# A change to a kernel

A Trainium2 kernel in raw Bass. Each change is traced through the code before it is run; then its result is given, and at the end why.

## The kernel

This version passes the check below. Parts that the changes do not touch are left out, as marked.

~~~python
from contextlib import ExitStack
import concourse.bass as bass
import numpy as np
from concourse import mybir
F32 = mybir.dt.float32
ALU = mybir.AluOpType
ACT = mybir.ActivationFunctionType
AX = mybir.AxisListType
P = 128
S = 64
XY = S * S
C = 32
# ... lines 13 to 16 left out
QB = 4
# ... lines 18 to 55 left out
def fourier_operator(nc, barrier, ps, x, y_img, d, step0):
    ctx = ExitStack()
    sb = lambda n, s: ctx.enter_context(nc.sbuf_tensor("fno_" + n, s, F32))
    own = []
    def sem(n):
        own.append(ctx.enter_context(nc.semaphore(n)))
        return own[-1]
    V = sb("V", [P, NQ, XY])
    XS = sb("XS", [P, KY, KX // 2, 2, B])
# ... lines 65 to 70 left out
    ident = sb("ident", [P, P])
# ... lines 72 to 83 left out
    O = stage[:].rearrange("p (q k m) -> p q k m", q=NQ, k=KY)
    xs_flat = XS[:].rearrange("p k x s b -> p (k x s b)")
    T2 = [xs_flat[0:4 * KX, 768 * k:768 * (k + 1)].rearrange("p (k n) -> p k n", n=P) for k in range(2)]
    G = xs_flat[:, 3072:3072 + 1536].rearrange("p (x m) -> p x m", m=2 * KY)
# ... lines 88 to 109 left out
    def sync_program(sp):
        n = 0
        sp.dma_start(V0[0:B, 0, :], x).then_inc(s_x, 16)
        sp.dma_start(ident[:], d["ident"]).then_inc(s_x, 16)
        sp.wait_ge(s_zero, 1)
        sp.dma_start(V0[B:B + 3, 0, :], d["grid"]).then_inc(s_x, 16)
        for dst, src in ((fy, d["fy"]), (fx, d["fx"]), (ix, d["ix"]), (iy, d["iy"]), (lifts, d["lifts"]),
                         (lift, d["lift"]), (avg4, d["avg4"])):
            sp.dma_start(dst[:] if dst is not lifts else dst, src).then_inc(s_const, 16); n += 1
# ... lines 119 to 133 left out
        def v_rows(q0, q1):
# ... lines 135 to 137 left out
            sp.dma_start(V[QB + 3:C, q0:q1, :], d["zero"].unsqueeze(1).broadcast_to([C - QB - 3, n, XY])).then_inc(s_rows, 16)
# ... lines 139 to 154 left out
    def keep_clock(pe, bank, n):
        for _ in range(n):
            pe.matmul(ps[:, bank, :], ident[:], stage[:, 0:512], start=True, stop=True)
    def pe_forward(pe, n0, nq, source, first):
        def turn(t):
# ... lines 160 to 164 left out
            for j in range(4):
                piece = slice(512 * s + P * j, 512 * s + P * (j + 1))
                mm = pe.transpose(ps[:, t % 3, P * j:P * (j + 1)], source[:, q, piece], ident[:])
# ... lines 168 to 177 left out
        def turn_y1(q, g):
# ... lines 179 to 183 left out
            for j in range(4):
                mm = pe.transpose(ps[:, 5 + g, P * j:P * (j + 1)], Y1[:, 4 * g + j, :], ident[:])
# ... lines 186 to 209 left out
    def xs_copy(op, q, b, h, c, bank=5):
        src = ps[C * b:C * (b + 1), bank:bank + 3, 0:384].rearrange("p g (k m) -> p g k m", k=4)[:, :, :, 48 * c + 24 * h:48 * c + 24 * h + 24]
        r = 64 * h + 32 * c
        dst = XS[r:r + 32].rearrange("p (g k) x s b -> p g k (x s) b", g=3)[:, :, :, :, QB * q + b]
        return op(dst, src)
    def act_copy(dst, src):
        return nc.scalar.activation(dst, src, ACT.Copy)
    def act_forward(act, n0, nq, first):
        def ready(t):
            q, s = divmod(t, NSUB)
            v = V[:, q, 512 * s:512 * (s + 1)]
            act.activation(v, v, ACT.Relu, bias=shift, scale=scale).then_inc(s_v, 1)
# ... lines 222 to 263 left out
    def pe_lift(pe):
# ... lines 265 to 273 left out
        pe.transpose(ps[:, 3, 0:P], lift[:], ident[:]).then_inc(s_lift, 1)
# ... lines 275 to 297 left out
    def pe_mix(pe, m):
# ... lines 299 to 301 left out
        pe.transpose(ps[:, 0, 0:P], ident[:], ident[:])
# ... lines 303 to 312 left out
    def o_copy(op, k, b):
        src = ps[0:C, 4 * (k % 2):4 * (k % 2) + 4, 0:384].rearrange("p g (m q b) -> p g m q b", q=NQ, b=QB)[:, :, :, :, b]
        dst = O[C * b:C * (b + 1), :, k, :].rearrange("p q (g m) -> p g m q", g=4)
        return op(dst, src)
# ... lines 317 to 326 left out
    def pe_inverse(pe, m):
        def turn_o(q):
            if q:
                pe.wait_ge(s_g2, (m * NQ + q) * 4)
            for g in range(2):
                for j in range(3):
                    k = 6 * g + 2 * j
                    mm = pe.transpose(ps[0:4 * KX, g, P * j:P * (j + 1)], O[:, q, k:k + 2, :].rearrange("p k m -> p (k m)"), ident[:])
# ... lines 335 to 343 left out
        def turn_g(q):
            pe.wait_ge(s_g, (m * NQ + q) * 3 + 3)
            for g in range(4):
# ... lines 347 to 350 left out
                for j in range(4):
                    mm = pe.transpose(ps[0:8 * KY, g % 2, P * j:P * (j + 1)],
                                      G[:, 16 * g + 4 * j:16 * g + 4 * j + 4, :].rearrange("p x m -> p (x m)"), ident[:])
# ... lines 354 to 382 left out
    def dve_inverse(dve, m):
# ... lines 384 to 413 left out
        nc.vector.scalar_tensor_tensor(sq, dev, dev, var, ALU.mult, ALU.add).then_inc(s_bn, 1)
        dve.wait_ge(s_bnp, 2 * m + 2)
        nc.vector.tensor_scalar(agg[:, 4:5], ps[:, 1, 0:1], BN_EPS, None, ALU.add).then_inc(s_bn, 1)
# ... lines 417 to 421 left out
        nc.vector.tensor_tensor(agg[:, 7:8], ps[:, 0, 0:1], w_b, ALU.add).then_inc(s_scl, 1)
# ... lines 423 to 427 left out
    def act_inverse(act, m):
        def g(q):
            for g in range(3):
# ... lines 431 to 434 left out
                dst = G.rearrange("p x (k r) -> p k x r", r=2)[:, 4 * g:4 * g + 4]
                nc.scalar.activation(dst, src, ACT.Copy).then_inc(s_g, 1)
        def vw(q, s):
            t = q * NSUB + s
            act.wait_ge(s_st, m * 64 + t + 1)
            act.activation(V[:, q, 512 * s:512 * (s + 1)], ps[:, 4 + t % 4, :], ACT.Identity, bias=wb_col[:]).then_inc(s_vw, 1)
# ... lines 441 to 453 left out
    def tensor_program(pe):
# ... lines 455 to 459 left out
        with pe.Fori(0, L - 1) as l:
# ... lines 461 to 477 left out
    def scalar_program(act):
# ... lines 479 to 481 left out
        with act.Fori(0, L - 1) as l:
# ... lines 483 to 494 left out
        act.activation(qb[:, 1:2], ps[0:QB, 4, 0:1], ACT.Identity, bias=qb[:, 0:1]).then_inc(s_qc, 1)
        act.wait_ge(s_qc, 3)
        for t in range(NQ * NSUB):
            q, s = divmod(t, NSUB)
            act.wait_ge(s_q, t + 2)
            act.activation(V[0:QB, q, 512 * s:512 * (s + 1)], ps[0:QB, t % 4, :], ACT.Identity, bias=qb[:, 1:2]).then_inc(s_qv, 1)
    def vector_program(dve):
# ... lines 502 to 507 left out
        with dve.Fori(0, L - 1) as l:
# ... lines 509 to 526 left out
    return ctx, dict(sync=sync_program, tensor=tensor_program, scalar=scalar_program, vector=vector_program,
                     gpsimd=gpsimd_program), step0 + 3 * L, own
D = 64
T = 192
NP = 16
NC = 3
ROW = NC * D
# ... lines 534 to 537 left out
def signals(nc, ctx, tag, names):
    return [ctx.enter_context(nc.semaphore(f"{tag}_{n}")) for n in names]
def wait_apart(eng, m, *waits):
    waits = [(sem, eng.snap(value)) for sem, value in waits]
    eng.wait_ge(m.weights, 16)
    for sem, value in waits:
        eng.wait_ge(sem, value)
def pair(t, n, w=ROW):
    return t[:, bass.ds(n * w, w)]
def bcast(ap, w):
    return ap.unsqueeze(2).broadcast_to(list(ap.shape) + [w])
def rolled(m, s, nth, nprep, steps, before=lambda: None, values=None):
    def program(eng):
# ... lines 551 to 553 left out
        eng.wait_ge(m.ln.rstd, nth)
        with eng.Fori(0, NP // 2) as it:
            m.turn = it
            if values:
                for v in values(it):
                    eng.wait_ge(m.weights, v)
            for step in steps:
                for k in range(2):
                    step(eng, 2 * it + k, k)
    return program
def layer_norm(nc, m, j, eps=LN_EPS, src=None):
    s = m.ln
    src = m.H if src is None else src
    h3, xc3, sq3 = (t[:].rearrange("p (n d) -> p n d", d=D) for t in (src, m.XC, m.SQ))
    def vector(dve):
        nc.vector.tensor_reduce(m.msum[:], h3, AX.X, ALU.add).then_inc(s.dve, 1)
# ... lines 570 to 574 left out
        nc.vector.tensor_reduce(m.ssq[:], sq3, AX.X, ALU.add).then_inc(s.dve, 1)
        dve.wait_ge(s.dve, 5 * j + 4)
        nc.vector.tensor_scalar(m.var[:], m.ssq[:], 1.0 / D, eps, ALU.mult, ALU.add).then_inc(s.dve, 1)
# ... lines 578 to 580 left out
    def gpsimd(pool):
        pool.wait_ge(s.dve, 5 * j + 5)
        pool.wait_ge(s.mhalf, 1)
        nc.gpsimd.tensor_tensor(m.rstd[:], m.var[:], m.mhalf[:], ALU.pow).then_inc(s.rstd, 1)
    return dict(vector=vector, scalar=scalar, gpsimd=gpsimd)
def attention(nc, ctx, work, m, d, nth):
    wb = m.weight
    sb = lambda n, s: work.enter_context(nc.sbuf_tensor("att_" + n, s, F32))
    s = Names()
    (s.prep, s.xn, s.turned, s.xt, s.proj, s.qk, s.v, s.scores, s.centred, s.probs, s.turnedp, s.pt,
     s.heads, s.ready, s.turnedo, s.ot, s.out, s.free) = signals(nc, ctx, "att", (
        "prep", "xn", "turned", "xt", "proj", "qk", "v", "scores", "centred", "probs", "turnedp", "pt",
        "heads", "ready", "turnedo", "ot", "out", "free"))
    ps, ident, H = m.ps, m.ident, m.H
    wqk = wb("wqk", [D + 1, 2 * D])
    wv = wb("wv", [D + 1, D + 2])
    wo = wb("wo", [D + 1, D])
    L2 = range(2)
    xn = [sb(f"xn{k}", [P, NC, D + 1]) for k in L2]
    xt = [sb(f"xt{k}", [D + 1, NC, P]) for k in L2]
# ... lines 601 to 612 left out
    def sync(sp):
        for dst, src in ((wqk, d["att_wqk"]), (wv, d["att_wv"]), (wo, d["att_wo"])):
            m.n_weights += 1
            sp.dma_start(dst[:], src).then_inc(m.weights, 16)
    def prep():
# ... lines 618 to 622 left out
        nc.vector.memset(m.junk[:], 0.0).then_inc(s.free, 2)
    def normalise(dve, n, k):
        dve.wait_ge(s.free, n + 1)
        nc.vector.tensor_tensor(xn[k][:, :, 0:D], pair(m.XC, n).rearrange("p (c d) -> p c d", d=D),
                                bcast(pair(m.rstd, n, NC), D), ALU.mult).then_inc(s.xn, 1)
    def turn_x(pe, n, k):
        pe.wait_ge(s.xn, n + 1)
        for c in range(NC):
            mm = pe.transpose(bank(k, 0)[0:D + 1, P * c:P * (c + 1)], xn[k][:, c, :], ident[:])
        mm.then_inc(s.turned, 1)
    def copy_xt(act, n, k):
        act.wait_ge(s.turned, n + 1)
        nc.scalar.activation(xt[k][:].rearrange("p c n -> p (c n)"), bank(k, 0)[0:D + 1, 0:NC * P], ACT.Copy).then_inc(s.xt, 1)
    def project(pe, n, k):
        pe.wait_ge(s.xt, n + 1)
        x = xt[k][:].rearrange("p c n -> p (c n)")
        for j in range(2):
            pe.matmul(bank(k, 1 + j)[0:D, 0:NC * P], wqk[:, D * j:D * (j + 1)], x, start=True, stop=True)
        for c in range(NC):
            mm = pe.matmul(bank(k, 3)[:, (D + 2) * c:(D + 2) * (c + 1)], xt[k][:, c, :], wv[:], start=True, stop=True)
# ... lines 643 to 647 left out
        src = bank(k, 3)[:, 0:(D + 2) * NC].rearrange("p (c e) -> p c e", c=NC)
# ... lines 649 to 660 left out
        src = ps[:, 4 * k:4 * k + 2, :].rearrange("p g (c t) -> p (g c) t", t=256)[:, 0:NC, 0:T]
# ... lines 662 to 669 left out
            mm = nc.scalar.activation(pr[k][h, :, :, h].rearrange("p c e t -> p (c e) t"),
                                      sc[k][h].rearrange("p c (e t) -> p (c e) t", t=D), ACT.Exp, scale=D ** -0.5)
        mm.then_inc(s.probs, 1)
    def turn_probs(pe, n, k):
        pe.wait_ge(s.probs, n + 1)
        for c in range(NC):
            for e in range(NC):
                mm = pe.transpose(bank(k, c)[:, P * e:P * (e + 1)], pr[k][:, c, e, :], ident[:])
        mm.then_inc(s.turnedp, 1)
    def copy_pt(dve, n, k):
        dve.wait_ge(s.turnedp, n + 1)
        nc.vector.tensor_copy(pt[k][:].rearrange("p c e t -> p c (e t)"), ps[:, 4 * k:4 * k + 3, 0:NC * P]).then_inc(s.pt, 1)
    def heads(pe, n, k):
        pe.wait_ge(s.pt, n + 1)
        pe.wait_ge(s.v, n + 1)
        for c in range(NC):
            for e in range(NC):
                mm = pe.matmul(bank(k, 3)[:, (D + 1) * c:(D + 1) * (c + 1)], pt[k][:, c, e, :], v[k][:, e, :],
                               start=(e == 0), stop=(e == NC - 1), skip_group_check=True)
        mm.then_inc(s.heads, 1)
    def divide(dve, n, k):
        src = bank(k, 3)[:, 0:(D + 1) * NC].rearrange("p (c e) -> p c e", c=NC)
        dve.wait_ge(s.heads, n + 1)
        nc.vector.reciprocal(rs[k][:, 0, :], src[:, :, D])
        nc.vector.tensor_tensor(rs[k][:, 1, :], mask[k][:, 0, :], mask[k][:, 1, :], ALU.mult).then_inc(s.ready, 1)
        dve.wait_ge(s.ready, 3 * n + 1)
        nc.vector.tensor_tensor(rs[k][:, 0, :], rs[k][:, 0, :], rs[k][:, 1, :], ALU.mult).then_inc(s.ready, 1)
        dve.wait_ge(s.ready, 3 * n + 2)
        nc.vector.tensor_tensor(o[k][:, :, 0:D], src[:, :, 0:D], bcast(rs[k][:, 0, :], D), ALU.mult).then_inc(s.ready, 1)
    def turn_out(pe, n, k):
        pe.wait_ge(s.ready, 3 * n + 3)
        for c in range(NC):
            mm = pe.transpose(bank(k, 0)[0:D + 1, P * c:P * (c + 1)], o[k][:, c, :], ident[:])
        mm.then_inc(s.turnedo, 1)
    def copy_ot(act, n, k):
        act.wait_ge(s.turnedo, n + 1)
        nc.scalar.activation(ot[k][:].rearrange("p c n -> p (c n)"), bank(k, 0)[0:D + 1, 0:NC * P], ACT.Copy).then_inc(s.ot, 1)
    def project_out(pe, n, k):
        pe.wait_ge(s.ot, n + 1)
        for c in range(NC):
            mm = pe.matmul(bank(k, 1)[:, D * c:D * (c + 1)], ot[k][:, c, :], wo[:], start=True, stop=True)
        mm.then_inc(s.out, 1)
    def add_out(dve, n, k):
        dve.wait_ge(s.out, n + 1)
        nc.vector.tensor_tensor(pair(H, n), pair(H, n), bank(k, 1)[:, 0:ROW], ALU.add).then_inc(s.free, 1)
    return dict(sync=sync,
                tensor=rolled(m, s, nth, NPREP, [turn_x, project, scores, turn_probs, heads, turn_out, project_out]),
                scalar=rolled(m, s, nth, NPREP, [copy_xt, copy_qk, exponent, copy_ot]),
                vector=rolled(m, s, nth, NPREP, [normalise, copy_v, centre, copy_pt, divide, add_out], prep))
def common(nc, ctx):
    sb = lambda n, s: ctx.enter_context(nc.sbuf_tensor(n, s, F32))
    m = Names()
# ... lines 722 to 728 stand in the diff
        assert len(shape) == 2 and used[0] + shape[1] <= WEIGHTS, name
        used[0] += shape[1]
        return arena[0:shape[0], used[0] - shape[1]:used[0]]
    m.weight = weight
    m.n_weights = 0
    m.weights = ctx.enter_context(nc.semaphore("token_weights"))
    m.ln = Names()
    (m.ln.dve, m.ln.square, m.ln.rstd, m.ln.mhalf, m.ln.twice) = signals(nc, ctx, "ln", (
        "dve", "square", "rstd", "mhalf", "twice"))
    return m
def slices(nc, ctx, work, m, d, nth):
    wb = m.weight
    sb = lambda n, s: work.enter_context(nc.sbuf_tensor("sl_" + n, s, F32))
    s = Names()
    (s.prep, s.wsl, s.wslc, s.wab, s.wabc, s.xn, s.turned, s.xt, s.logits, s.centred, s.expd, s.weights,
     s.z, s.zn, s.turnedw, s.wt, s.turnedz, s.zt, s.st, s.stc, s.qv, s.qvc, s.s, s.sd, s.probs, s.turnedp,
     s.pt, s.ow, s.own, s.out, s.free) = signals(nc, ctx, "sl", (
        "prep", "wsl", "wslc", "wab", "wabc", "xn", "turned", "xt", "logits", "centred", "expd", "weights",
        "z", "zn", "turnedw", "wt", "turnedz", "zt", "st", "stc", "qv", "qvc", "s", "sd", "probs",
        "turnedp", "pt", "ow", "own", "out", "free"))
    ps, ident, H = m.ps, m.ident, m.H
    HD, G, HP = 8, 64, 4
    wx = wb("wx", [D, HD * (D + 1)])
    ws = wb("ws", [D, G])
    rows = wb("rows", [D + 1, 2 * HD * G])
    wfx = wb("wfx", [D + 1, HD * D])
    wq, wk, wv = wb("wq", [D, D]), wb("wk", [D, D]), wb("wv", [D, D])
    wout = wb("wout", [D, HD * D])
    bout = wb("bout", [P, D])
    wsl = wb("wsl", [D + 1, HD * G])
    wqk = wb("wqk", [P, D])
    wvo = wb("wvo", [P, HP * D])
    L2 = range(2)
    xn = [sb(f"xn{k}", [P, NC, D + 1]) for k in L2]
    xt = [sb(f"xt{k}", [D + 1, NC, P]) for k in L2]
    top = [sb(f"top{k}", [P, NC * HD]) for k in L2]
    rec = [sb(f"rec{k}", [P, 2, NC * HD]) for k in L2]
    w = [sb(f"w{k}", [P, NC, HD * G]) for k in L2]
    wt = [sb(f"wt{k}", [P, NC, HP, P]) for k in L2]
    nz = [sb(f"nz{k}", [P, 2 * HP]) for k in L2]
    zn = [sb(f"zn{k}", [P, 2, HP, D + 1]) for k in L2]
    zt = [sb(f"zt{k}", [D + 1, 2, HP, P]) for k in L2]
    st = [sb(f"st{k}", [P, HP, 2, G]) for k in L2]
    qt = [sb(f"qt{k}", [P, HP, 2, G]) for k in L2]
    vo = [sb(f"vo{k}", [P, HP, 2, D + 1]) for k in L2]
    tops = [sb(f"tops{k}", [P, 8]) for k in L2]
    ss = [sb(f"ss{k}", [P, HP, 2, G]) for k in L2]
    pr = [sb(f"pr{k}", [P, HP, 2, P]) for k in L2]
    pt = [sb(f"pt{k}", [P, HP, 2, P]) for k in L2]
    ro = [sb(f"ro{k}", [P, 8]) for k in L2]
    ow = [sb(f"ow{k}", [P, HP, 2, D]) for k in L2]
    bank = lambda k, b: ps[:, 4 * k + b, :]
    NPREP = 6 + 5
    def sync(sp):
        for dst, src in ((wx, "wx"), (ws, "ws"), (wfx, "wfx"), (wq, "wqT"), (wk, "wkT"), (wv, "wvT"), (wout, "wout")):
            m.n_weights += 1
            sp.dma_start(dst[:], d["ffn_" + src]).then_inc(m.weights, 16)
# ... lines 786 to 801 left out
    def weights_vector():
# ... lines 803 to 807 left out
        dve.memset(m.junk[:], 0.0).then_inc(s.free, 2)
# ... lines 809 to 816 left out
        dve.tensor_tensor(wsl[D:D + 1], wsl[D:D + 1], rows[D:D + 1, 0:HD * G], ALU.add).then_inc(s.wslc, 1)
# ... lines 818 to 822 left out
        dve.memset(m.junk[:], 0.0).then_inc(s.prep, 5)
    def normalise(dve, n, k):
        dve.wait_ge(s.free, n + 1)
        nc.vector.tensor_tensor(xn[k][:, :, 0:D], pair(m.XC, n).rearrange("p (c d) -> p c d", d=D),
                                bcast(pair(m.rstd, n, NC), D), ALU.mult).then_inc(s.xn, 1)
    def turn_x(pe, n, k):
        pe.wait_ge(s.xn, n + 1)
        for c in range(NC):
            mm = pe.transpose(bank(k, 0)[0:D + 1, P * c:P * (c + 1)], xn[k][:, c, :], ident[:])
        mm.then_inc(s.turned, 1)
    def copy_xt(act, n, k):
        act.wait_ge(s.turned, n + 1)
        nc.scalar.activation(xt[k][:].rearrange("p c n -> p (c n)"), bank(k, 0)[0:D + 1, 0:NC * P], ACT.Copy).then_inc(s.xt, 1)
    def logits(pe, n, k):
        pe.wait_ge(s.xt, n + 1)
        for c in range(NC):
            mm = pe.matmul(bank(k, 1 + c), xt[k][:, c, :], wsl[:], start=True, stop=True)
        mm.then_inc(s.logits, 1)
    def centre(dve, n, k):
        src = ps[:, 4 * k + 1:4 * k + 4, :].rearrange("p c (h g) -> p (c h) g", g=G)
        dst = w[k][:].rearrange("p c (h g) -> p (c h) g", g=G)
# ... lines 844 to 846 left out
        nc.vector.tensor_tensor(dst, src, bcast(top[k][:], G), ALU.subtract).then_inc(s.centred, 1)
# ... lines 848 to 850 left out
    def weigh(dve, n, k):
        e = w[k][:].rearrange("p c (h g) -> p (c h) g", g=G)
        dve.wait_ge(s.expd, n + 1)
        nc.vector.tensor_reduce(rec[k][:, 0, :], e, AX.X, ALU.add).then_inc(s.weights, 1)
# ... lines 855 to 867 left out
    def turn_weights(pe, n, k):
        for c in range(NC):
            if c == 2:
                pe.wait_ge(s.wt, 2 * n + 1)
            for hp in range(HP):
                mm = pe.transpose(bank(k, 2 + c % 2)[:, P * hp:P * (hp + 1)], w[k][:, c, P * hp:P * (hp + 1)], ident[:])
            if c:
                mm.then_inc(s.turnedw, 1)
    def copy_wt(act, n, k):
        act.wait_ge(s.turnedw, 2 * n + 1)
        nc.scalar.activation(wt[k][:, 0:2].rearrange("p c h n -> p c (h n)"), ps[:, 4 * k + 2:4 * k + 4, :], ACT.Copy).then_inc(s.wt, 1)
        act.wait_ge(s.turnedw, 2 * n + 2)
        nc.scalar.activation(wt[k][:, 2].rearrange("p h n -> p (h n)"), bank(k, 2), ACT.Copy).then_inc(s.wt, 1)
    def slice_means(dve, n, k):
# ... lines 882 to 884 left out
        nc.vector.tensor_scalar(nzv, z[:, :, :, D], 1e-5, None, ALU.add).then_inc(s.zn, 1)
# ... lines 886 to 890 left out
    def turn_z(pe, n, k):
        pe.wait_ge(s.zn, 4 * n + 4)
        for b in range(2):
            for hp in range(HP):
                mm = pe.transpose(bank(k, b)[0:D + 1, P * hp:P * (hp + 1)], zn[k][:, b, hp, :], ident[:])
# ... lines 896 to 899 left out
    def slice_tokens(pe, n, k):
        pe.wait_ge(s.wt, 2 * n + 2)
# ... lines 902 to 935 left out
        src = bank(k, 1).rearrange("p (m g) -> p m g", g=G)
# ... lines 937 to 947 left out
    def turn_probs(pe, n, k):
        pe.wait_ge(s.probs, n + 1)
        for hp in range(HP):
            for b in range(2):
                q = 2 * hp + b
                mm = pe.transpose(bank(k, 2 + q // 4)[:, P * (q % 4):P * (q % 4 + 1)], pr[k][:, hp, b, :], ident[:])
        mm.then_inc(s.turnedp, 1)
    def copy_pt(dve, n, k):
        dve.wait_ge(s.turnedp, n + 1)
        nc.vector.tensor_copy(pt[k][:].rearrange("p (a h) b n -> p a (h b n)", a=2), ps[:, 4 * k + 2:4 * k + 4, :]).then_inc(s.pt, 1)
    def slice_out(pe, n, k):
        pe.wait_ge(s.pt, n + 1)
        for hp in range(HP):
            for b in range(2):
                q = 2 * hp + b
                mm = pe.matmul(bank(k, q // 4)[:, (D + 1) * (q % 4):(D + 1) * (q % 4 + 1)], pt[k][:, hp, b, :], vo[k][:, hp, b, :], start=True, stop=True)
        mm.then_inc(s.ow, 1)
    def divide(dve, n, k):
        src = ps[:, 4 * k:4 * k + 2, 0:(D + 1) * 4].rearrange("p a (m e) -> p a m e", m=4)
        rv = ro[k][:].rearrange("p (a m) -> p a m", a=2)
        dve.wait_ge(s.ow, n + 1)
        nc.vector.reciprocal(rv, src[:, :, :, D]).then_inc(s.own, 1)
        dve.wait_ge(s.own, 3 * n + 1)
        dst = ow[k][:].rearrange("p (a h) b e -> p a (h b) e", a=2)
        for a in range(2):
            nc.vector.tensor_tensor(dst[:, a], src[:, a, :, 0:D], bcast(rv[:, a, :], D), ALU.mult).then_inc(s.own, 1)
    def spread(pe, n, k):
        pe.wait_ge(s.own, 3 * n + 3)
        for b in range(2):
            for c in range(NC):
                for hp in range(HP):
                    mm = pe.matmul(bank(k, 2)[D * b:D * (b + 1), D * c:D * (c + 1)], wt[k][:, c, hp, D * b:D * (b + 1)], ow[k][:, hp, b, :],
                                   start=(hp == 0), stop=(hp == HP - 1), skip_group_check=True)
        mm.then_inc(s.out, 1)
    def add_out(dve, n, k):
        h3 = pair(H, n).rearrange("p (c d) -> p c d", d=D)
        dve.wait_ge(s.out, n + 1)
        nc.vector.tensor_tensor(xn[k][:, :, 0:D], bank(k, 2)[:, 0:ROW].rearrange("p (c d) -> p c d", d=D),
                                bout[:].unsqueeze(1).broadcast_to([P, NC, D]), ALU.add).then_inc(s.outb, 1)
        dve.wait_ge(s.outb, n + 1)
        nc.vector.tensor_tensor(h3, h3, xn[k][:, :, 0:D], ALU.add).then_inc(s.free, 1)
    s.outb = ctx.enter_context(nc.semaphore("sl_outb"))
    r = lambda steps, before=lambda: None: rolled(m, s, nth, NPREP, steps, before)
    loop = r([turn_x, logits, gather, turn_weights, turn_z, slice_tokens, slice_qv, slice_scores, turn_probs, slice_out, spread])
    def tensor(pe):
        weights_tensor(pe)
        loop(pe)
    return dict(sync=sync, tensor=tensor,
                scalar=r([copy_xt, exponent, copy_wt, copy_qv, exponent_slices]),
                vector=r([normalise, centre, weigh, slice_means, copy_zt, copy_st, centre_slices, copy_pt, divide, add_out], weights_vector))
class Link:
    def __init__(self, eng, sem, base):
        self.eng, self.sem, self.base, self.n = eng, sem, base, 0
    def __call__(self, instruction):
        self.n += 1
        instruction.then_inc(self.sem, 1)
        self.eng.wait_ge(self.sem, self.base + self.n)
def experts(nc, ctx, work, m, d, nth):
    wb = m.weight
# ... lines 1007 to 1029 stand in the diff
    lg = [sb(f"lg{k}", [P, NC, E]) for k in L2]
    TOP = sb("TOP", [P, N * 2])
    IX = sb("IX", [P, N * 2])
    ga = sb("ga", [P, 4, N])
    WF = sb("WF", [P, N * E])
# ... lines 1035 to 1050 stand in the diff
        m.n_weights += 1
# ... lines 1052 to 1057 stand in the diff
            nc.vector.memset(xt[k][D:D + 1], 1.0).then_inc(s.prep, 1)
# ... lines 1059 to 1064 stand in the diff
                                bcast(pair(m.rstd, n, NC), D), ALU.mult).then_inc(s.xn, 1)
    def turn_x(pe, n, k):
        pe.wait_ge(s.xn, n + 1)
        for c in range(NC):
            mm = pe.transpose(ps[0:D + 1, k, P * c:P * (c + 1)], xn[k][:, c, :], ident[:])
        mm.then_inc(s.turned, 1)
    def copy_xt(act, n, k):
        act.wait_ge(s.turned, n + 1)
# ... lines 1073 to 1081 stand in the diff
            mm = pe.matmul(ps[:, 2 + k, E * c:E * (c + 1)], xt[k][:, c, :], wr[:], start=True, stop=True)
        mm.then_inc(s.router, 1)
    def pick(dve, n, k):
        dve.wait_ge(s.router, n + 1)
        nc.vector.tensor_copy(lg[k][:].rearrange("p c e -> p (c e)"), ps[:, 2 + k, 0:NC * E]).then_inc(s.best, 1)
        for c in range(NC):
            nc.vector.max(best[k][:, c, :], ps[:, 2 + k, E * c:E * (c + 1)]).then_inc(s.best, 1)
        dve.wait_ge(s.best, 8 * n + 4)
        nc.vector.tensor_copy(two[k][:], best[k][:, :, 0:2]).then_inc(s.best, 1)
        for c in range(NC):
            nc.vector.max_index(index[k][:, c, :], best[k][:, c, :], lg[k][:, c, :]).then_inc(s.best, 1)
        dve.wait_ge(s.best, 8 * n + 8)
        nc.vector.tensor_copy(pair(TOP, n, 2 * NC), two[k][:].rearrange("p c e -> p (c e)"))
        dve.wait_ge(s.xta, n + 1)
        nc.vector.tensor_copy(pair(IX, n, 2 * NC).rearrange("p (c e) -> p c e", e=2), index[k][:, :, 0:2]).then_inc(s.free, 1)
    t1, t2 = (TOP[:].rearrange("p (n e) -> p n e", e=2)[:, :, j] for j in range(2))
    i1, i2 = (IX[:].rearrange("p (n e) -> p n e", e=2)[:, :, j] for j in range(2))
    wf3, wg3 = (t[:].rearrange("p (n e) -> p n e", e=E) for t in (WF, WG))
    def gates(dve):
        dve.wait_ge(s.free, NP + 2)
        link = Link(dve, s.gates, 0)
        io = iota[:].unsqueeze(1).broadcast_to([P, N, E])
        link(nc.vector.tensor_tensor(ga[:, 0, :], t2, t1, ALU.subtract))
        dve.wait_ge(s.exps, 1)
        link(nc.vector.tensor_scalar(ga[:, 2, :], ga[:, 1, :], 1.0, None, ALU.add))
        link(nc.vector.reciprocal(ga[:, 2, :], ga[:, 2, :]))
        link(nc.vector.tensor_tensor(ga[:, 3, :], ga[:, 1, :], ga[:, 2, :], ALU.mult))
        link(nc.vector.tensor_tensor(wf3, io, bcast(i1, E), ALU.is_equal))
        link(nc.vector.tensor_tensor(wf3, wf3, bcast(ga[:, 2, :], E), ALU.mult))
        link(nc.vector.tensor_tensor(wg3, io, bcast(i2, E), ALU.is_equal))
        link(nc.vector.tensor_tensor(wg3, wg3, bcast(ga[:, 3, :], E), ALU.mult))
        link(nc.vector.tensor_tensor(WF[:], WF[:], WG[:], ALU.add))
    def exps(act):
        act.wait_ge(s.gates, 1)
        nc.scalar.activation(ga[:, 1, :], ga[:, 0, :], ACT.Exp).then_inc(s.exps, 1)
    def stage_gates(dve, n, k):
# ... lines 1118 to 1184 stand in the diff
        nc.vector.tensor_tensor(m.SQ[:].rearrange("p (n d) -> p n d", d=D), m.XC[:].rearrange("p (n d) -> p n d", d=D),
                                bcast(m.rstd[:], D), ALU.mult).then_inc(m.ln.twice, 1)
        dve.wait_ge(m.ln.twice, 1)
    return dict(vector=vector)
def recurrence(nc, ctx, work, m, d, nth):
    wb = m.weight
    sb = lambda n, s: work.enter_context(nc.sbuf_tensor("rw_" + n, s, F32))
    s = Names()
    (s.prep, s.xn, s.turned, s.xf, s.mixed, s.proj, s.projc, s.projd, s.second, s.cum, s.decays, s.sq,
     s.norms, s.rkk, s.keys, s.mats, s.masked, s.tokmaj, s.out, s.on, s.sq2, s.gr, s.turnedo, s.ot, s.y,
     s.free, s.gated) = signals(nc, ctx, "rw", (
        "prep", "xn", "turned", "xf", "mixed", "proj", "projc", "projd", "second", "cum", "decays", "sq",
        "norms", "rkk", "keys", "mats", "masked", "tokmaj", "out", "on", "sq2", "gr", "turnedo", "ot", "y",
        "free", "gated"))
    wtok, inv_pe, inv_dve, chunk_pe, chunk_dve = ([ctx.enter_context(nc.semaphore(f"rw_{n}{k}")) for k in range(2)]
                                                  for n in ("wtok", "inv_pe", "inv_dve", "chunk_pe", "chunk_dve"))
    ps, ident, H = m.ps, m.ident, m.H
    L2 = range(2)
    CH = NC
    DECAY = -0.6065306597126334
    GN_EPS = D * 1e-5
    block = {n: wb(n, [P, P]) for n in ("W_r", "W_k", "A_w", "A_a", "B_w", "B_a")}
    wv = wb("wv", [P, D])
    ag = wb("ag", [P, 2 * D])
    bg = wb("bg", [P, D])
    wo = wb("wo", [D, D])
    cols = wb("cols", [P, 12])
    rowsb = wb("rows", [P, 4 * D])
    tri = wb("tri", [D, P])
    maskT = wb("maskT", [P, P])
    levT = wb("levT", [P, 5 * D])
    lev0 = wb("lev0", [P, 2 * D])
    ones = wb("ones", [P, P])
    eye = wb("eye", [P, D])
    xn = [sb(f"xn{k}", [P, CH, D + 1]) for k in L2]
    xf = [sb(f"xf{k}", [P, 1 + T]) for k in L2]
    dl = [sb(f"dl{k}", [P, T]) for k in L2]
    xm = [sb(f"xm{k}", [P, 6, T]) for k in L2]
    R = [sb(f"R{k}", [P, CH, D]) for k in L2]
    K = [sb(f"K{k}", [P, CH, D]) for k in L2]
    za = [sb(f"za{k}", [P, 2, T]) for k in L2]
    gh = [sb(f"gh{k}", [P, 2, T]) for k in L2]
    V = [sb(f"V{k}", [P, CH, D]) for k in L2]
    a = [sb(f"a{k}", [P, CH, D]) for k in L2]
    wt = [sb(f"wt{k}", [D, CH, P]) for k in L2]
    ce = [sb(f"ce{k}", [P, CH, 2, D]) for k in L2]
    ci = [sb(f"ci{k}", [P, CH, D]) for k in L2]
    kk = [sb(f"kk{k}", [P, CH, D]) for k in L2]
    nr = [sb(f"nr{k}", [P, T]) for k in L2]
    k2 = [sb(f"k2{k}", [P, CH, D]) for k in L2]
    rk = [sb(f"rk{k}", [P, CH, D]) for k in L2]
    ar = [sb(f"ar{k}", [P, CH, 2, D]) for k in L2]
# ... lines 1237 to 1248 left out
    S = [sb(f"S{k}", [P, D]) for k in L2]
# ... lines 1250 to 1258 left out
    def sync(sp):
# ... lines 1260 to 1264 left out
        for dst, n in ((wv, "W_v"), (ag, "A_g")):
            for b in range(2):
                m.n_weights += 1
                sp.dma_start(dst[half(b)], d["rw_" + n]).then_inc(m.weights, 16)
        for dst, n in ((bg, "B_g"), (wo, "W_o"), (tri, "tri"), (maskT, "maskT"), (levT, "levT"), (lev0, "lev0"), (ones, "ones"), (eye, "eye2")):
            m.n_weights += 1
            sp.dma_start(dst[:], d["rw_" + n]).then_inc(m.weights, 16)
# ... lines 1272 to 1274 left out
    def zero():
# ... lines 1276 to 1278 left out
    def prep():
# ... lines 1280 to 1284 left out
        nc.vector.memset(m.junk[:], 0.0).then_inc(s.free, 2)
        nc.vector.wait_ge(m.weights, 16 * m.n_weights)
        nc.vector.tensor_scalar(cols[:, 10:11], cols[:, 7:8], -1.0, 1.0, ALU.mult, ALU.add).then_inc(s.prep, 1)
        nc.vector.tensor_scalar(cols[:, 11:12], cols[:, 9:10], 0.5, None, ALU.mult).then_inc(s.prep, 1)
    def normalise(dve, n, k):
        dve.wait_ge(s.free, n + 1)
        nc.vector.tensor_tensor(xn[k][:, :, 0:D], pair(m.XC, n).rearrange("p (c d) -> p c d", d=D),
                                bcast(pair(m.rstd, n, NC), D), ALU.mult).then_inc(s.xn, 1)
    def turn_x(pe, n, k):
        if k == 0:
            pe.wait_ge(s.xn, n + 1)
            pe.transpose(bank(k, 3)[:, 0:P], ident[:], ident[:])
# ... lines 1297 to 1304 left out
    def mix(dve, n, k):
# ... lines 1306 to 1308 left out
        for i in range(6):
            ins = nc.vector.scalar_tensor_tensor(xm[k][:, i, :], dl[k][:], cols[:, i:i + 1], xf[k][:, 1:], ALU.mult, ALU.add)
# ... lines 1311 to 1343 left out
    def rates(dve, n, k):
        dve.wait_ge(s.second, n + 1)
        nc.vector.tensor_tensor(wt[k][:], bank(k, 1)[0:D, 0:CH * P].rearrange("p (c e) -> p c e", c=CH),
                                rowsb[0:D, 0:P].unsqueeze(1).broadcast_to([D, CH, P]), ALU.add).then_inc(wtok[k], 1)
        nc.vector.tensor_scalar(nr[k][:], bank(k, 2)[:, 0:T], 1e-24, None, ALU.max).then_inc(wtok[k], 1)
    def sigmoids(act, n, k):
        act.wait_ge(s.second, n + 1)
        nc.scalar.activation(a[k][:].rearrange("p c d -> p (c d)"), bank(k, 0)[:, 0:T], ACT.Tanh, bias=cols[:, 11:12], scale=0.5).then_inc(s.sq, 1)
        act.wait_ge(wtok[k], 4 * m.turn + 1)
        nc.scalar.activation(wt[k][:], wt[k][:], ACT.Tanh, scale=0.5).then_inc(s.sq, 1)
# ... lines 1354 to 1356 left out
    def finish_rates(dve, n, k):
        dve.wait_ge(s.sq, 2 * n + 2)
        nc.vector.tensor_scalar(wt[k][:], wt[k][:], DECAY / 2, DECAY / 2, ALU.mult, ALU.add).then_inc(wtok[k], 1)
        nc.vector.tensor_scalar(a[k][:], a[k][:], 0.5, 0.5, ALU.mult, ALU.add)
        nc.vector.tensor_scalar(gh[k][:], gh[k][:], 0.5, 0.5, ALU.mult, ALU.add).then_inc(wtok[k], 1)
    def cumulate(pe, n, k):
        pe.wait_ge(wtok[k], 4 * m.turn + 3)
        for c in range(CH):
            mm = pe.matmul(bank(k, 3)[:, P * c:P * (c + 1)], wt[k][:, c, :], tri[:], start=True, stop=True)
# ... lines 1366 to 1368 left out
        src = bank(k, 3)[:, 0:CH * P]
        nc.scalar.activation(ce[k][:].rearrange("p c j t -> p (c j t)"), src, ACT.Exp)
        nc.scalar.activation(ci[k][:], src.rearrange("p (c e) -> p c e", c=CH)[:, :, 0:D], ACT.Exp, scale=-1.0).then_inc(s.decays, 1)
    def keys(dve, n, k):
        link = Link(dve, s.keys, 5 * n)
# ... lines 1374 to 1376 left out
        link(v.reciprocal(nr[k][:], nr[k][:]))
        v.tensor_tensor(kk[k][:], kk[k][:], third(nr[k][:]), ALU.mult)
        link(v.tensor_scalar(k2[k][:], a[k][:], cols[:, 7:8], cols[:, 10:11], ALU.mult, ALU.add))
        v.tensor_tensor(a[k][:], kk[k][:], a[k][:], ALU.mult)
        link(v.tensor_tensor(k2[k][:], K[k][:], k2[k][:], ALU.mult))
# ... lines 1382 to 1386 left out
        link(v.tensor_tensor(ka[k][:], k2[k][:], ci[k][:], ALU.mult))
        for j, t in enumerate((be, ka)):
            ins = v.tensor_tensor(bk[k][:, j], t[k][:], bcast(ce[k][:, :, 0, D - 1], D), ALU.mult)
        link(ins)
# ... lines 1391 to 1410 left out
    def mask(dve, n, k):
        link = Link(dve, s.masked, 3 * n)
# ... lines 1413 to 1419 left out
        link(v.tensor_tensor(mb[k][:], bank(k, 0)[:, 0:CH * P].rearrange("p (c e) -> p c e", c=CH), mt, ALU.mult))
# ... lines 1421 to 1424 left out
        link(ins)
# ... lines 1426 to 1493 left out
    def keep_state(dve, n, k, c):
# ... lines 1495 to 1497 left out
        elif c + 1 < CH:
            nc.vector.scalar_tensor_tensor(S[k][:], S[k][:], ce[k][:, c, 0, D - 1:D], bank(k, 2)[:, 0:D], ALU.mult, ALU.add).then_inc(chunk_dve[k], 1)
        else:
            nc.vector.tensor_reduce(gn[k][:, 0, :], third(bank(k, 3)[:, 0:T]), AX.X, ALU.add).then_inc(chunk_dve[k], 1)
# ... lines 1502 to 1510 left out
    def group_norm(dve, n, k):
        v = nc.vector
        link = Link(dve, s.on, 8 * n)
        o3 = o[k][:, :, 0:D]
        dve.wait_ge(chunk_dve[k], at(2, 2))
        link(v.tensor_scalar(gn[k][:, 1, :], gn[k][:, 0, :], 1.0 / D, None, ALU.mult))
        link(v.tensor_tensor(o3, third(bank(k, 3)[:, 0:T]), bcast(gn[k][:, 1, :], D), ALU.subtract))
        dve.wait_ge(s.sq2, n + 1)
        link(v.tensor_reduce(gn[k][:, 2, :], osq[k][:], AX.X, ALU.add))
        link(v.tensor_scalar(gn[k][:, 3, :], gn[k][:, 2, :], 1.0 / D, GN_EPS, ALU.mult, ALU.add))
        dve.wait_ge(s.gr, n + 1)
        link(v.tensor_tensor(o3, o3, bcast(gn[k][:, 4, :], D), ALU.mult))
        link(v.tensor_tensor(o3, o3, rowsb[:, 2 * D:3 * D].unsqueeze(1).broadcast_to([P, CH, D]), ALU.mult))
        dve.wait_ge(s.out, n + 1)
        v.tensor_copy(gn[k][:, 5, :], bank(k, 0)[:, 0:CH])
        link(v.tensor_tensor(o3, o3, rowsb[:, 3 * D:4 * D].unsqueeze(1).broadcast_to([P, CH, D]), ALU.add))
        link(v.tensor_tensor(V[k][:], V[k][:], bcast(gn[k][:, 5, :], D), ALU.mult))
        v.tensor_tensor(o3, o3, V[k][:], ALU.add).then_inc(s.gated, 1)
# ... lines 1529 to 1536 left out
    def turn_out(pe, n, k):
        pe.wait_ge(s.gated, 2 * n + 2)
        for c in range(CH):
            mm = pe.transpose(bank(k, 2)[0:D + 1, P * c:P * (c + 1)], o[k][:, c, :], ident[:])
# ... lines 1541 to 1549 left out
    def add_out(dve, n, k):
        dve.wait_ge(s.y, n + 1)
        nc.vector.tensor_tensor(pair(H, n), pair(H, n), bank(k, 3)[:, 0:T], ALU.add).then_inc(s.free, 1)
# ... lines 1553 to 1556 left out
    r = lambda steps, before=lambda: None, values=None: rolled(m, s, nth, NPREP, steps, before, values)
    def pe_values(it):
        return [2 * it + 1, 2 * it + 2, 5 * (2 * it) + 5, 5 * (2 * it + 1) + 5, 3 * (2 * it) + 3, 3 * (2 * it + 1) + 3] \
            + [10 * it + i for i in range(1, 11)] + [9 * it + i for i in range(1, 10)]
    return dict(sync=sync, zero=zero,
# ... lines 1562 to 1567 left out
def early_fusion(nc, x, txt, d, out):
    with ExitStack() as ctx:
        stage_done = ctx.enter_context(nc.semaphore("stage_done"))
        operator_done = ctx.enter_context(nc.semaphore("operator_done"))
        s_tokens = ctx.enter_context(nc.semaphore("tokens_loaded"))
        s_out = ctx.enter_context(nc.semaphore("out_written"))
        ps = ctx.enter_context(nc.psum_tensor("ps", [P, 8, 512], F32))
        y_img = nc.dram_tensor("image_tokens", [B, XY], F32, kind="Internal").ap()
# ... lines 1576 to 1578 left out
        def barrier(eng, k):
            eng.drain().then_inc(stage_done, 1)
            eng.wait_ge(stage_done, 5 * (k - step))
        fno_ctx, fno, step, fno_signals = fourier_operator(nc, operator_barrier, ps, x, y_img, d, 0)
        fno_ctx.close()
        m = common(nc, ctx)
        m.ps = ps
        m.ident = ctx.enter_context(nc.sbuf_tensor("tok_ident", [P, P], F32))
# ... lines 1587 to 1590 left out
        for make, nth in ((attention, 1), (slices, 2), (recurrence, 3), (experts, 5)):
            work = ExitStack()
            blocks.append(make(nc, ctx, work, m, d, nth))
            work.close()
        att, sli, rec, moe = blocks
        halves = [slice(D * b, D * (b + 1)) for b in range(2)]
        h4 = m.H[:].rearrange("p (q c d) -> p q c d", q=NP, c=NC)
        def load(sp):
            sp.dma_start(m.ident[:], d["ident"]).then_inc(s_tokens, 16)
# ... lines 1600 to 1607 left out
        def store(sp):
            dst = out.rearrange("(q b) (c t) d -> b c t q d", b=2, c=NC)
            for b, r in enumerate(halves):
                for c in range(NC):
                    sp.dma_start(dst[b, c], h4[r, :, c, :]).then_inc(s_out, 16)
            sp.wait_ge(s_out, 16 * 2 * NC)
        def program(name):
            def run(eng):
# ... lines 1616 to 1620 left out
                barrier(eng, step + 1)
# ... lines 1622 to 1624 left out
                barrier(eng, step + 2)
                if name == "sync":
                    load(eng)
                if name == "vector":
                    rec["zero"]()
                    moe["zero"]()
                if name == "gpsimd":
                    nc.gpsimd.memset(m.mhalf[:], -0.5).then_inc(m.ln.mhalf, 1)
                barrier(eng, step + 3)
                for n, block in enumerate((att, sli, rec)):
                    do(norm[n])
                    do(block)
                    barrier(eng, step + 4 + n)
                do(norm[3])
                do(twice)
                barrier(eng, step + 7)
                do(norm[4])
                do(moe)
                barrier(eng, step + 8)
# ... lines 1644 to 1646 left out
        block = ctx.enter_context(nc.Block())
# ... lines 1648 to 1652 left out
def token_arrays(i):
# ... lines 1654 to 1656 left out
    a["ident"]=np.eye(128,dtype=np.float32)
# ... lines 1658 to 1671 left out
    a["moe_gb"]=np.stack([g("gamma"),g("beta")],1)
    a["moe_wr"]=cat([g("Wr"),r(g("br"))],0)
    a["moe_w1"]=cat([g("W1").transpose(1,0,2).reshape(64,1024),g("b1").reshape(1,1024)],0)
    a["moe_w2"]=g("W2").transpose(1,0,2).reshape(128,512)
    a["moe_b2"]=g("b2")
# ... lines 1677 to 1696 left out
def operator_arrays(i):
# ... lines 1698 to 1702 left out
    a["zero"] = np.zeros((C - QB - 3, XY), np.float32)
# ... lines 1704 to 1735 left out
~~~

## The check

Each version is built for the chip and then run in the instruction-level simulator with its race detector on. The run must end, and the outputs must be finite and agree with the reference within bounds. A version can fail by a data race, a semaphore race, a deadlock, NaN or inf, wrong values, a read of memory that it has not written, or a refusal by the build. The simulator fills memory that was never written with NaN and refuses most reads of bytes that still belong to an earlier tile.

## Change 1, to the kernel above

~~~diff
--- before.py
+++ after.py
@@ -722,7 +722,7 @@
     m.H, m.XC, m.SQ = sb("H", [P, NP * ROW]), sb("XC", [P, NP * ROW]), sb("SQ", [P, NP * ROW])
     N = NP * NC
     m.msum, m.mean, m.ssq, m.var, m.rstd, m.mhalf = (sb(n, [P, N]) for n in ("msum", "mean", "ssq", "var", "rstd", "mhalf"))
-    m.junk, m.junk2 = sb("junk", [1, 1]), sb("junk2", [1, 1])
+    m.junk, m.junk2, m.junk3 = (sb(n, [1, 1]) for n in ("junk", "junk2", "junk3"))
     arena = sb("weights", [P, WEIGHTS])
     used = [0]
     def weight(name, shape):
@@ -1007,23 +1007,22 @@
     sb = lambda n, s, t=F32: work.enter_context(nc.sbuf_tensor("moe_" + n, s, t))
     s = Names()
     (s.prep, s.xn, s.turned, s.xt, s.xta, s.router, s.best, s.free, s.gates, s.exps, s.wp, s.turnedw, s.wt,
-     s.zero, s.hid0, s.hid1, s.gelu0, s.gelu1, s.outs, s.bias, s.done, s.free2) = signals(nc, ctx, "moe", (
+     s.zero, s.hid, s.gelu, s.outs, s.bias, s.biased, s.done, s.free2, s.xtz) = signals(nc, ctx, "moe", (
         "prep", "xn", "turned", "xt", "xta", "router", "best", "free", "gates", "exps", "wp", "turnedw",
-        "wt", "zero", "hid0", "hid1", "gelu0", "gelu1", "outs", "bias", "done", "free2"))
+        "wt", "zero", "hid", "gelu", "outs", "bias", "biased", "done", "free2", "xtz"))
     ps, ident, H = m.ps, m.ident, m.H
     E, HID = 8, 128
-    hid, gelu = (s.hid0, s.hid1), (s.gelu0, s.gelu1)
     N = NP * NC
     gb = wb("gb", [D, 2])
     wr = wb("wr", [D + 1, E])
-    w1 = wb("w1", [D + 1, E * HID])
+    w1 = wb("w1", [P, E * HID])
     w2 = wb("w2", [HID, E * D])
     b2 = wb("b2", [32 * NC, ROW])
     iota = wb("iota", [P, E])
     L2 = range(2)
     xn = [sb(f"xn{k}", [P, NC, D + 1]) for k in L2]
     xt = [sb(f"xt{k}", [D + 1, NC, P]) for k in L2]
-    XTA = sb("XTA", [D + 1, NP * NC * P])
+    XTA = sb("XTA", [P, NP * NC * P])
     best = [sb(f"best{k}", [P, NC, E]) for k in L2]
     two = [sb(f"two{k}", [P, NC, 2]) for k in L2]
     index = [sb(f"index{k}", [P, NC, E], mybir.dt.uint32) for k in L2]
@@ -1035,16 +1034,17 @@
     WG = sb("WG", [P, N * E])
     wp = [sb(f"wp{k}", [P, NC, 32]) for k in L2]
     wt = [sb(f"wt{k}", [32 * NC, P]) for k in L2]
-    ht = [[sb(f"ht{k}{q}", [HID, NC * P]) for q in L2] for k in L2]
+    ht = [sb(f"ht{q}", [HID, NC * P]) for q in L2]
     prod = [sb(f"prod{k}", [P, NC, E, D]) for k in L2]
     red = [sb(f"red{k}", [P, NC, D]) for k in L2]
-    hb = lambda k: ps[:, 6 + k, :]
+    hb = lambda e: ps[:, 7 - e % 2, :]
+    gate_bank = ps[:, 6, :]
     NPREP = 6
     def sync(sp):
-        for dst, src in ((gb, "moe_gb"), (wr, "moe_wr"), (w1, "moe_w1"), (w2, "moe_w2")):
+        sp.wait_ge(s.zero, 2)
+        for dst, src in ((gb, "moe_gb"), (wr, "moe_wr"), (w1[0:D + 1], "moe_w1"), (w2, "moe_w2")):
             m.n_weights += 1
             sp.dma_start(dst[:], d[src]).then_inc(m.weights, 16)
-        sp.wait_ge(s.zero, 1)
         for c in range(NC):
             m.n_weights += 1
             sp.dma_start(b2[32 * c:32 * c + E, D * c:D * (c + 1)], d["moe_b2"]).then_inc(m.weights, 16)
@@ -1052,6 +1052,7 @@
         sp.dma_start(iota[:], d["iota8"].broadcast_to([P, E])).then_inc(m.weights, 16)
     def zero():
         nc.vector.memset(b2[:], 0.0).then_inc(s.zero, 1)
+        nc.vector.memset(w1[D:P], 0.0).then_inc(s.zero, 1)
     def prep():
         for k in L2:
             nc.vector.memset(xn[k][:, :, D:D + 1], 1.0).then_inc(s.prep, 1)
@@ -1059,6 +1060,7 @@
             nc.vector.memset(wp[k][:], 0.0).then_inc(s.prep, 1)
         nc.vector.memset(m.junk[:], 0.0).then_inc(s.free, 2)
         nc.vector.memset(m.junk2[:], 0.0).then_inc(s.free2, 2)
+        nc.vector.memset(m.junk3[:], 0.0).then_inc(s.outs, 2)
     def normalise(dve, n, k):
         dve.wait_ge(s.free, n + 1)
         nc.vector.tensor_tensor(xn[k][:, :, 0:D], pair(m.XC, n).rearrange("p (c d) -> p c d", d=D),
@@ -1073,9 +1075,13 @@
         act.wait_ge(s.free, n + 1)
         nc.scalar.activation(xt[k][0:D].rearrange("p c n -> p (c n)"), ps[0:D, k, 0:NC * P], ACT.Identity,
                              bias=gb[:, 1:2], scale=gb[:, 0:1]).then_inc(s.xt, 1)
+    def zero_xt():
+        nc.gpsimd.wait_ge(m.ln.rstd, nth)
+        nc.gpsimd.memset(XTA[D:P], 0.0).then_inc(s.xtz, 1)
     def keep_xt(pool, n, k):
+        pool.wait_ge(s.xtz, 1)
         pool.wait_ge(s.xt, n + 1)
-        nc.gpsimd.tensor_copy(pair(XTA, n, NC * P), xt[k][:].rearrange("p c n -> p (c n)")).then_inc(s.xta, 1)
+        nc.gpsimd.tensor_copy(pair(XTA[0:D + 1], n, NC * P), xt[k][:].rearrange("p c n -> p (c n)")).then_inc(s.xta, 1)
     def router(pe, n, k):
         pe.wait_ge(s.xt, n + 1)
         for c in range(NC):
@@ -1118,67 +1124,83 @@
         dve.wait_ge(s.free2, n + 1)
         nc.vector.tensor_copy(wp[k][:, :, 0:E], pair(WF, n, NC * E).rearrange("p (c e) -> p c e", e=E)).then_inc(s.wp, 1)
     def turn_gates(pe, n, k):
-        wait_apart(pe, m, (s.wp, n + 1), (s.free2, n + 1))
-        pe.transpose(hb(k)[0:32 * NC, 0:P], wp[k][:].rearrange("p c e -> p (c e)"), ident[:]).then_inc(s.turnedw, 1)
+        wait_apart(pe, m, (s.wp, n + 1))
+        pe.transpose(gate_bank[0:32 * NC, 0:P], wp[k][:].rearrange("p c e -> p (c e)"), ident[:]).then_inc(s.turnedw, 1)
     def copy_gates(dve, n, k):
         dve.wait_ge(s.turnedw, n + 1)
-        nc.vector.tensor_copy(wt[k][:], hb(k)[0:32 * NC, 0:P]).then_inc(s.wt, 1)
-    def hidden(pe, it, k, e):
-        n = 2 * it + k
+        nc.vector.tensor_copy(wt[k][:], gate_bank[0:32 * NC, 0:P]).then_inc(s.wt, 1)
+    def biases(pe, n, k):
+        pe.wait_ge(s.wt, n + 1)
+        pe.matmul(gate_bank[:, 0:ROW], wt[k][:], b2[:], start=True, stop=True).then_inc(s.bias, 1)
+    def add_biases(dve, n, k):
+        dve.wait_ge(s.bias, n + 1)
+        nc.vector.tensor_tensor(pair(H, n), pair(H, n), gate_bank[:, 0:ROW], ALU.add).then_inc(s.biased, 1)
+    def hidden(pe, n, e):
+        if e == 1:
+            pe.wait_ge(s.biased, n + 1)
+        pe.matmul(hb(e)[:, 0:NC * P], w1[:, HID * e:HID * (e + 1)], pair(XTA, n, NC * P), start=True, stop=True).then_inc(s.hid, 1)
+    def activate(act, n, e):
+        act.wait_ge(s.hid, 8 * n + e + 1)
+        act.wait_ge(s.outs, 8 * n + e + 1)
+        nc.scalar.activation(ht[e % 2][:], hb(e)[:, 0:NC * P], ACT.Gelu).then_inc(s.gelu, 1)
+    def outputs(pe, n, k, e):
         if e == 0:
-            pe.wait_ge(s.wt, n + 1)
-        else:
-            pe.wait_ge(gelu[k], 8 * it + e)
-        pe.matmul(hb(k)[:, 0:NC * P], w1[:, HID * e:HID * (e + 1)], pair(XTA, n, NC * P), start=True, stop=True).then_inc(hid[k], 1)
-    def activate(act, it, k, e):
-        act.wait_ge(hid[k], 8 * it + e + 1)
-        if e >= 2:
-            act.wait_ge(s.outs, 16 * it + 2 * (e - 2) + k + 1)
-        nc.scalar.activation(ht[k][e % 2][:], hb(k)[:, 0:NC * P], ACT.Gelu).then_inc(gelu[k], 1)
-    def outputs(pe, it, k, e):
-        pe.wait_ge(gelu[k], 8 * it + e + 1)
+            pe.wait_ge(s.free2, n + 1)
+        pe.wait_ge(s.gelu, 8 * n + e + 1)
         for c in range(NC):
-            mm = pe.matmul(ps[:, 3 * k + c, D * e:D * (e + 1)], ht[k][e % 2][:, P * c:P * (c + 1)], w2[:, D * e:D * (e + 1)], start=True, stop=True)
+            mm = pe.matmul(ps[:, 3 * k + c, D * e:D * (e + 1)], ht[e % 2][:, P * c:P * (c + 1)], w2[:, D * e:D * (e + 1)], start=True, stop=True)
         mm.then_inc(s.outs, 1)
-    def biases(pe, n, k):
-        pe.matmul(hb(k)[:, 0:ROW], wt[k][:], b2[:], start=True, stop=True).then_inc(s.bias, 1)
     def combine(dve, n, k):
         h = pair(H, n)
-        dve.wait_ge(s.bias, n + 1)
-        link = Link(dve, s.done, 3 * n)
+        dve.wait_ge(s.outs, 8 * n + 8 + 2)
+        link = Link(dve, s.done, 2 * n)
         for c in range(NC):
             ins = nc.vector.tensor_tensor(prod[k][:, c], ps[:, 3 * k + c, :].rearrange("p (e d) -> p e d", d=D), bcast(wp[k][:, c, 0:E], D), ALU.mult)
         link(ins)
         link(nc.vector.tensor_reduce(red[k][:], prod[k][:].rearrange("p c e d -> p c d e"), AX.X, ALU.add))
-        link(nc.vector.tensor_tensor(h, h, red[k][:].rearrange("p c d -> p (c d)"), ALU.add))
-        nc.vector.tensor_tensor(h, h, hb(k)[:, 0:ROW], ALU.add).then_inc(s.free2, 1)
+        dve.wait_ge(s.biased, n + 1)
+        nc.vector.tensor_tensor(h, h, red[k][:].rearrange("p c d -> p (c d)"), ALU.add).then_inc(s.free2, 1)
     r = lambda steps, before=lambda: None: rolled(m, s, nth, NPREP, steps, before)
     def tensor(pe):
         r([turn_x, router])(pe)
         pe.wait_ge(s.xta, NP)
         pe.wait_ge(s.gates, 9)
         with pe.Fori(0, NP // 2) as it:
-            for k in L2: turn_gates(pe, 2 * it + k, k)
-            for k in L2: hidden(pe, it, k, 0)
-            for e in range(E):
-                for k in L2:
-                    if e + 1 < E:
-                        hidden(pe, it, k, e + 1)
-                    outputs(pe, it, k, e)
-            for k in L2: biases(pe, 2 * it + k, k)
+            for k in L2:
+                n = 2 * it + k
+                turn_gates(pe, n, k)
+                hidden(pe, n, 0)
+                biases(pe, n, k)
+                hidden(pe, n, 1)
+                for e in range(E):
+                    outputs(pe, n, k, e)
+                    if e + 2 < E:
+                        hidden(pe, n, e + 2)
     def scalar(act):
         r([copy_xt])(act)
         exps(act)
-        with act.Fori(0, NP // 2) as it:
+        with act.Fori(0, NP) as n:
             for e in range(E):
-                for k in L2: activate(act, it, k, e)
+                activate(act, n, e)
     def vector(dve):
         r([normalise, pick], prep)(dve)
         gates(dve)
-        with dve.Fori(0, NP // 2) as it:
-            for step in (stage_gates, copy_gates, combine):
-                for k in L2: step(dve, 2 * it + k, k)
-    return dict(sync=sync, tensor=tensor, scalar=scalar, vector=vector, gpsimd=r([keep_xt]), zero=zero)
+        for k in L2:
+            stage_gates(dve, k, k)
+        copy_gates(dve, 0, 0)
+        add_biases(dve, 0, 0)
+        with dve.Fori(0, NP // 2 - 1) as it:
+            for k in L2:
+                n = 2 * it + k
+                copy_gates(dve, n + 1, 1 - k)
+                add_biases(dve, n + 1, 1 - k)
+                combine(dve, n, k)
+                stage_gates(dve, n + 2, k)
+        copy_gates(dve, NP - 1, 1)
+        add_biases(dve, NP - 1, 1)
+        for k in L2:
+            combine(dve, NP - 2 + k, k)
+    return dict(sync=sync, tensor=tensor, scalar=scalar, vector=vector, gpsimd=r([keep_xt], zero_xt), zero=zero)
 def second_norm(nc, m, s):
     def vector(dve):
         dve.wait_ge(m.ln.rstd, s)
~~~

### Trace

1. Hunks in order.
 - `common`: adds `m.junk3`, [1,1].
 - Names: `hid0, hid1, gelu0, gelu1` become `hid, gelu`; `biased, xtz` are added. `w1` and `XTA` grow from 65 to 128 partitions. `ht` goes from four tiles to two. `hb(e)` is bank 7 for even e and bank 6 for odd e; `gate_bank` is bank 6.
 - `sync`: waits `s.zero` at 2 before all expert loads. `zero()` also clears `w1[D:P]`.
 - `prep`: `junk3` memset adds 2 to `s.outs`.
 - `zero_xt` clears `XTA[D:P]` on GpSimd; `keep_xt` waits `s.xtz`.
 - Expert phase: serial over n in PE and ACT, software-pipelined in DVE. Banks 0-5 hold outputs; banks 6 and 7 hold hidden values and gates.

2. Names. The tuple runs prep … zero, hid, gelu, outs, bias, biased, done, free2, xtz. The string list has the same 22 in the same order, and the old list also had 22. No name is shifted and no semaphore is added in total. `hid0`, `gelu[k]` and `hb(k)` have no remaining printed use.

3. Space. `w1` and `XTA` keep their bytes per partition, since only rows are added. `ht` frees 2 × 1536 bytes; `junk3` adds 4 bytes before padding. The growth in other blocks is tiny, so no sum is needed.

4. New rows of `w1`. Contraction now covers rows 0 to 127. Rows 64..127 come from `nc.vector.memset(w1[D:P], 0.0)`; rows 0..64 come from the DMA into `w1[0:D + 1]`. Row 64 is written twice: could zero land over b1? `sp.wait_ge(s.zero, 2)` precedes the DMA, and both increments to 2 are the DVE memsets, so b1 lands last. `weight` gives each weight its own arena columns, so taller rows overlap no other weight. The vector program calls `moe["zero"]()` before `barrier(eng, step + 3)`, and no SP wait feeds that call, so the earlier SP wait cannot hang. The number of loads on `m.weights` is unchanged.

5. New rows of `XTA`. Does anything write row 64 late, or read rows 65..127 unwritten? The memset increments `s.xtz`; every `keep_xt` waits for 1 before copying rows 0..64. The Trainium skill's GPSIMD page says consecutive Pool instructions are not a barrier between the Q7 cores, so this wait matters, and it is there. PE waits `s.xta` at NP = 16 before any `hidden`, which orders both writes. Start partition 64 with 64 rows is used on both memsets. The memory belonged to earlier blocks, but `barrier(eng, step + 7)` precedes `do(moe)`. Where `before()` falls in `rolled` is left out, but the explicit `xtz` wait covers either place relative to the prep wait.

6. `s.outs` has two producers, DVE with +2 and PE with +1 each. Can a wait be met by the wrong one? Number g = 8n+e. After `outputs` g the value is g+3. `activate` g waits g+1, which means `outputs` g-2 is done.
 - g=0 waits 1 and g=1 waits 2: both met by the DVE +2. PE's first increment needs `gelu` ≥ 1, which needs ACT past the wait on that +2, so the producers are ordered.
 - g=2 waits 3: `outputs` 0 has finished with `ht[0]`.
 - g=127 waits 128: `outputs` 125 has finished with `ht[1]`.
 The two `ht` tiles are therefore safe. `combine(n)` waits 8n+10, the value after `outputs` 8n+7; at n=0 this is 10, at n=15 it is 130.

7. Bank 7. `hidden(n,0)` writes it after `outputs(n-1,7)`. Could ACT still be reading (n-1,6)? PE already passed `pe.wait_ge(s.gelu, 8 * n + e + 1)` for that expert. `hidden(n,e+2)` likewise follows `outputs(n,e)`, whose `gelu` wait proves the same bank was read.

8. Bank 6, where the `free2` wait was dropped from `turn_gates`. The sequence for n is transpose, DVE copy, biases matmul, DVE add, then `hidden(n,1)`.
 - Transpose: the preceding ACT read is (n-1,7), closed by the `gelu` wait in `outputs(n-1,7)`.
 - Biases matmul: `pe.wait_ge(s.wt, n + 1)` follows the copy.
 - `hidden(n,1)`: `pe.wait_ge(s.biased, n + 1)` follows the add.
 `hidden(n,0)` runs in bank 7 during the copy, so PE and DVE are in different banks. At n=0 the `add_biases` of DVE gives `biased` = 1 and releases expert 1. The skill's PSUM page reports a same-bank, same-quadrant access by two engines as an error even on disjoint columns; none is found here.

9. Banks 0-5. Slot k is rewritten at `outputs(n,0)` after `free2` ≥ n+1. It starts at 2, so n=0 and 1 pass; n=2 waits 3, `combine(0)`; n=15 waits 16, `combine(13)`. Combine reads the other slot while PE fills this one. First use: the router and transpose reads finished before `s.gates` 9 and `s.xta` 16. Each matmul starts its own columns, with no open accumulation for a cleared bit to damage.

10. DVE schedule. Before the loop: stage 0, stage 1, copy 0, add 0. it=0: copy 1, add 1, combine 0, stage 2; then copy 2 (slot 0), add 2, combine 1, stage 3. it=3 begins copy 7 (slot 1), combine 6, stage 8. it=6 ends with copy 14, combine 13, stage 15. The tail is copy 15, add 15, combine 14, combine 15. All 16 indices appear once in every role, with slot n%2.

11. Cycle? DVE `copy_gates(n+1)` stands before `combine(n)`. It needs PE's `turn_gates(n+1)`, which follows `outputs(n,7)` and needs stage n+1, already done after combine n-1. `outputs(n,0)` needs only combine n-2. No step waits for `combine(n)` before `turn_gates(n+1)`, so the wait graph is open. At the end n=15 needs combine 13, done in the loop.

12. Reused SBUF. `stage_gates(n+2)` overwrites `wp[k]`: PE's read by transpose n closed at `copy_gates(n)`'s `turnedw` wait, and combine n at `free2` ≥ n+3. `copy_gates(n+2)` overwrites `wt[k]`: biases n was waited for in `add_biases(n)`. For `H`, `add_biases(n)` writes and `combine(n)` waits `s.biased` n+1 before its add. `Link` has base 2n and two links; the three products end in order on the DVE FIFO before the reduce's wait.

13. Operands. `gate_bank[:, 0:ROW]` from K=96 and 192 columns fits one bank; `hb` takes 384 columns. DVE adds have one PSUM input. GpSimd touches only SBUF. Static n in `pair` gives constant offsets. Register-held wait values on PE rise to 16it+1..16it+16; the register allocator's limit cannot be settled from the printed lines.

14. No fault was met. The riskiest new access is the bank 6 transpose without `free2`, closed by the `gelu` wait of `outputs(n-1,7)`; next is the mixed `s.outs`, closed by ACT's own first wait. The forecast is a pass, with register pressure at the build as the residual doubt.

Verdict before the run: it passes the check (chance of passing: 80 in 100).

### Result

The version passed the check.

## Why change 1 passed

A near version failed with a data race:

~~~text
RaceCondition: Serialization hazard (Pool instruction with Q7 core 4 writing SBUF partitions 64-79 then Pool instruction with Q7 core 0 writing SBUF partitions 64-79): the earlier instruction is Pool instruction #31 and engine Pool is only synchronized with Pool instructions through #30 when the current instruction issues; two Q7 cores both reading, or both writing, the same 16 SBUF partitions at the same time can corrupt data and hang the Pool engine (seen on trn2 hardware). Make the Pool engine wait for the earlier instruction's completion before it issues the current one.
Earlier instruction:
[cut]
~~~

From that version to this one:

~~~diff
--- before.py
+++ after.py
@@ -1077,4 +1077,5 @@
                              bias=gb[:, 1:2], scale=gb[:, 0:1]).then_inc(s.xt, 1)
     def zero_xt():
+        nc.gpsimd.wait_ge(m.ln.rstd, nth)
         nc.gpsimd.memset(XTA[D:P], 0.0).then_inc(s.xtz, 1)
     def keep_xt(pool, n, k):
~~~

Where it could break: `nc.gpsimd.memset(XTA[D:P], 0.0)` starts at partition 64, so counted from the operand's start Q7 core 0 writes partitions 64-79. The pool program before it ends the fifth layer norm with `nc.gpsimd.tensor_tensor(m.rstd[:], ...)`, which starts at 0, so core 4 writes partitions 64-79 there. The tiles differ; the partitions are the same.

The near version lacks only `nc.gpsimd.wait_ge(m.ln.rstd, nth)`. Its message names core 4, then core 0, both writing 64-79; Pool #31 is likely that pow, since the message names no line. The pow carries `.then_inc(s.rstd, 1)`, so with nth = 5 the wait holds the memset until the fifth one has completed. The same-named wait in `rolled` comes too late: `before()` is not called in the printed lines after it, so it runs in the left-out lines ahead of it.

The next pair, memset then `keep_xt` on `XTA[0:D + 1]` (core 4 again, partition 64), is held by `pool.wait_ge(s.xtz, 1)`.

The rule comes from the message: two cores must not both write the same 16 partitions unless Pool waits for the earlier completion. The Trainium skill's GPSIMD page supports the basis: consecutive Pool instructions are no barrier between cores.

On a chip. No chip run of this version is shown, and a pass in the simulator leaves that open.

The trace in hindsight. Step 5 came nearest: it closed memset against `keep_xt` by `xtz`, rightly.

Step 5 claims too much in "the explicit `xtz` wait covers either place": that holds for the copy after the memset, which is all that `xtz` orders. The memset after the pow is held by `nc.gpsimd.wait_ge(m.ln.rstd, nth)`, which the trace never quotes. It weighed the place of `before()` against the prep wait only; the printed lines of `rolled` also place it ahead of the `m.ln.rstd` wait there, which therefore does not hold the memset.

Step 14 is false in "The riskiest new access is the bank 6 transpose": the near run broke at the Pool memset.

The counts in steps 2, 3, 6, 9 and 10 recount correctly. The pass settles step 13's doubt about registers at the build, and for this run the `s.outs` and bank 6 questions.

To carry over. When a Pool instruction is added whose operand starts at a partition other than 0, map cores from that start and compare with the Pool instruction before and after it, even on different tiles; each overlap by different cores needs a wait on the earlier one's completion.
